# Reworked prologue schedule across all engines, separate scratch for the weight squares, and the flag sum moved to another PSUM bank

A Trainium2 kernel in raw Bass, reviewed for correctness before it was run.

## The reference

~~~python
import numpy as np
import jax
import jax.numpy as jnp
def _softmax(x, axis=-1):
    return jax.nn.softmax(x, axis=axis)
def _gelu(x):
    return jax.nn.gelu(x, approximate=True)
def _silu(x):
    return jax.nn.silu(x)
def _sigmoid(x):
    return jax.nn.sigmoid(x)
def _layernorm(x, axis=-1, eps=1e-05):
    m = jnp.mean(x, axis=axis, keepdims=True)
    v = jnp.var(x, axis=axis, keepdims=True)
    return (x - m) / jnp.sqrt(v + eps)
def _scatter_add(tgt, idx, src, axis=0):
    return tgt.at[idx].add(src)
def _segment_sum(src, seg, n):
    return jax.ops.segment_sum(src, seg, n)
kernel_name = 'mk_macaron_d1_jaxref_r8_67fd59'
def setup_inputs(seed: int=0):
    np.random.seed(seed)
    _w = jnp.asarray
    def _L0_attn_setup():
        import jax, jax.numpy as jnp
        import numpy as np
        K_FACTOR = 0.5
        key = jax.random.key(seed)
        k1, k2, k3, k4 = jax.random.split(key, 4)
        B, S, H, I = (1, 256, 512, 1376)
        x = jax.random.normal(k1, (B, S, H), dtype=jnp.float32)
        w_gate = jax.random.normal(k2, (I, H), dtype=jnp.float32) * 0.02
        w_up = jax.random.normal(k3, (I, H), dtype=jnp.float32) * 0.02
        w_down = jax.random.normal(k4, (H, I), dtype=jnp.float32) * 0.02
        return {'x': x, 'w_gate': w_gate, 'w_up': w_up, 'w_down': w_down}
    _L0_attn_in = _L0_attn_setup()
    def _L0_ffn_setup():
        import jax, jax.numpy as jnp
        import numpy as np
        BATCH, SEQ, D = (2, 256, 512)
        K, TOPK, RANK = (64, 16, 16)
        ALPHA = 32.0
        SCALING = ALPHA / RANK
        key = jax.random.key(seed)
        k1, k2, k3, k4 = jax.random.split(key, 4)
        x = jax.random.normal(k1, (BATCH, SEQ, D), dtype=jnp.float32)
        A = jax.random.normal(k2, (K, RANK, D), dtype=jnp.float32) * 0.02
        B = jax.random.normal(k3, (K, D, RANK), dtype=jnp.float32) * 0.02
        Wr = jax.random.normal(k4, (K, D), dtype=jnp.float32) * 0.02
        return {'x': x, 'A': A, 'B': B, 'Wr': Wr}
    _L0_ffn_in = _L0_ffn_setup()
    _d = {'L0_attn_x': _L0_attn_in['x'], 'L0_attn_w_gate': _L0_attn_in['w_gate'], 'L0_attn_w_up': _L0_attn_in['w_up'], 'L0_attn_w_down': _L0_attn_in['w_down'], 'L0_ffn_A': _L0_ffn_in['A'], 'L0_ffn_B': _L0_ffn_in['B'], 'L0_ffn_Wr': _L0_ffn_in['Wr']}
    _x0 = _d['L0_attn_x']
    _d['L0_attn_x'] = jax.random.normal(jax.random.fold_in(jax.random.key(seed), 1), (8, 256, 512), dtype=_x0.dtype)
    del _x0
    return _d
def reference(L0_attn_x, L0_attn_w_gate, L0_attn_w_up, L0_attn_w_down, L0_ffn_A, L0_ffn_B, L0_ffn_Wr):
    def _L0_attn_ref(x, w_gate, w_up, w_down):
        import jax, jax.numpy as jnp
        import numpy as np
        K_FACTOR = 0.5
        s = jax.nn.silu(jnp.einsum('bsh,ih->bsi', x, w_gate))
        B, S, I = s.shape
        k = int(K_FACTOR * I)
        _, idx = jax.lax.top_k(-jnp.abs(s), k)
        flat = s.reshape(B * S, I)
        rows = jnp.arange(B * S)[:, None]
        flat = flat.at[rows, idx.reshape(B * S, k)].set(0.0)
        s = flat.reshape(B, S, I)
        s = s * jnp.einsum('bsh,ih->bsi', x, w_up)
        return jnp.einsum('bsi,hi->bsh', s, w_down)
    def _L0_ffn_ref(x, A, B, Wr):
        import jax, jax.numpy as jnp
        import numpy as np
        BATCH, SEQ, D = (2, 256, 512)
        K, TOPK, RANK = (64, 16, 16)
        ALPHA = 32.0
        SCALING = ALPHA / RANK
        prefix = x.shape[:-1]
        xf = x.reshape(-1, x.shape[-1])
        N = xf.shape[0]
        scores = xf @ Wr.T
        top_vals, top_idx = jax.lax.top_k(scores, TOPK)
        gates = jax.nn.softmax(top_vals, axis=-1)
        G = jnp.zeros((N, K), xf.dtype).at[jnp.arange(N)[:, None], top_idx].set(gates)
        h = jnp.einsum('nd,krd->nkr', xf, A)
        out = jnp.einsum('nkr,kdr->nd', h * G[:, :, None], B)
        return (out * SCALING).reshape(*prefix, -1)
    x = L0_attn_x
    x = x + 0.5 * _L0_ffn_ref(_layernorm(x, axis=-1), L0_ffn_A, L0_ffn_B, L0_ffn_Wr)
    x = x + _L0_attn_ref(_layernorm(x, axis=-1), L0_attn_w_gate, L0_attn_w_up, L0_attn_w_down)
    x = x + 0.5 * _L0_ffn_ref(_layernorm(x, axis=-1), L0_ffn_A, L0_ffn_B, L0_ffn_Wr)
    return x
_drawn_inputs = setup_inputs
def setup_inputs(seed=0):
    import zlib
    import numpy as np
    out = dict(_drawn_inputs(seed))
    spreads = {}
    factors = {'L0_ffn_A': 2.862, 'L0_ffn_B': 2.707, 'L0_ffn_Wr': 3.135}
    for name, (base, spread) in spreads.items():
        noise = np.random.default_rng([zlib.crc32(name.encode()), seed]).standard_normal(out[name].shape)
        drawn = base * np.exp(spread * noise) if base else spread * noise
        out[name] = jnp.asarray(drawn.astype(out[name].dtype))
    for name, factor in factors.items():
        out[name] = (out[name] * factor).astype(out[name].dtype)
    return out
~~~

## The kernel before

This version passed the check below.

Parts that the change does not touch are left out, as marked.

~~~python
from contextlib import ExitStack
import concourse.bass as bass
from concourse import mybir
ALU = mybir.AluOpType
ACT = mybir.ActivationFunctionType
AX = mybir.AxisListType
F32 = mybir.dt.float32
F16 = mybir.dt.float16
BF16 = mybir.dt.bfloat16
I32 = mybir.dt.int32
P = 128
BANK = 512
EPS = 1e-5
TOPK = 16
NEG = -3.0e38
ROUNDS = 7
DAMP = (1.0, 0.9, 0.6, 0.5, 0.4, 0.4)
GUESS = 5.7715e-4
SPACING = 8.95e-7
LEAD = 5
TURNED = 2
SLOTS = 9
class Matrix:
    def __init__(self, name, chunks, width, per_piece, last_rows, at, bank):
        self.name, self.chunks, self.width = name, chunks, width
        self.pieces = []
# ... lines 27 to 39 left out
class Chain:
    def __init__(self, engine, sem):
        self.engine, self.sem, self.count = engine, sem, 0
    def __call__(self, instruction):
        instruction.then_inc(self.sem, 1)
        self.count += 1
        self.engine.wait_ge(self.sem, self.count)
def build(nc, x, w_r, w_a, w_b, w_g, w_u, w_d, out):
    N, D = x.shape
    KE, KR, I = w_r.shape[1], w_a.shape[1], w_g.shape[1]
    RANK = KR // KE
    NT = N // P
    DC, RC, IC = D // P, KR // P, -(-I // P)
    IPAD = IC * P
    LAST = I - (IC - 1) * P
    ZEROED = I // 2
    assert 2 * ZEROED == I and D == BANK and KR == 2 * BANK and NT > LEAD + 6
    XS = float(2 ** 10)
    GATE_S = 2.0 ** -15
    VAL_S = 2.0 ** -45
    AT_A = DC * KE
    AT_B = AT_A + DC * KR
    AT_G = AT_B + RC * D
    STAGE = AT_G + IC * D
    MR = Matrix("r", DC, KE, DC, P, 0, 7)
    MA = Matrix("a", DC, KR, 1, P, AT_A, 5)
    MB = Matrix("b", RC, D, 2, P, AT_B, 0)
    MG = Matrix("g", DC, I, 1, P, AT_G, 2)
    MU = Matrix("u", DC, I, 1, P, 0, 0)
    MD = Matrix("d", IC, D, 2, LAST, AT_G, 0)
    MATS = [MR, MA, MB, MG, MU, MD]
# ... lines 71 to 76 left out
    with ExitStack() as ctx:
        def sb(name, shape, dt):
            return ctx.enter_context(nc.sbuf_tensor(name, shape, dt))
        def sem(name):
            return ctx.enter_context(nc.semaphore(name))
        ps = ctx.enter_context(nc.psum_tensor("ps", [P, 8 * BANK], F32))
        def bank(b, n=BANK, lo=0):
            return ps[:, b * BANK + lo:b * BANK + lo + n]
        DOWN, COMB, WIDE, EXP, SCORE = 0, 1, 2, 5, 7
# ... lines 86 to 88 left out
        H = IPAD // 2
# ... lines 90 to 175 left out
        val_ready, flag_ready, flag_summed = sem("val_ready"), sem("flag_ready"), sem("flag_summed")
        flag_read = sem("flag_read")
        masked_ready = sem("masked_ready")
        v_hi_ready, v_lo_ready = sem("v_hi_ready"), sem("v_lo_ready")
        vt_hi_loaded, vt_lo_loaded = sem("vt_hi_loaded"), sem("vt_lo_loaded")
        x2_ready = sem("x2_ready")
        dve_chain, pool_chain = sem("dve_chain"), sem("pool_chain")
        def pieces_before(m):
            return sum(len(k.pieces) for k in MATS[:MATS.index(m)])
        def squares(m, n):
            one = xt_2[1].rearrange("p c t -> p (c t)") if m is MD else signs[:, :]
            two = keep[:, :]
            return [one, two][(pieces_before(m) + n) % 2].bitcast(BF16)
        def staged(m, c, n, rows):
            a = mem[0:rows, m.at + c * m.width:m.at + (c + n) * m.width]
            return a.rearrange("p (c w) -> p c w", c=n)
        def wait_low(engine, m, piece):
            engine.wait_ge(w_lo_made, pieces_before(m) + piece + 1)
        def slot(t):
            return slots[t % SLOTS]
        def uses(t):
            return 16 * (t // SLOTS + 1)
        FULL = NT - LEAD
        block = ctx.enter_context(nc.Block())
        @block.sync
        def _(sp):
            def load_x(t):
                if t >= SLOTS:
                    sp.wait_ge(stored[t % SLOTS], uses(t - SLOTS))
                elif t >= x_here:
                    wait_low(sp, MD, len(MD.pieces) - 1)
                sp.dma_start(slot(t), x[t * P:(t + 1) * P, :]).then_inc(x_loaded[t % SLOTS], 16)
            def load_w(m):
                for n, (c, k, rows) in enumerate(m.pieces):
                    src = dram[m.name][c * P:c * P + (k - 1) * P + rows, :]
                    sp.dma_start(staged(m, c, k, rows), src.rearrange("(c p) w -> p c w", c=k)
                                 ).then_inc(w_loaded[m.name][n], 16)
            def store(t):
                sp.wait_ge(added, number[3, t] + 1)
                sp.dma_start(out[t * P:(t + 1) * P, :], slot(t)).then_inc(stored[t % SLOTS], 16)
            def turn_x(j, t):
                sp.wait_ge(x_hi_ready[j], t + 1)
                sp.wait_ge(x_lo_ready[j], t + 1)
                if j == 2:
                    if t == 1:
                        sp.wait_ge(norm_summed, pieces_before(MD) + len(MD.pieces))
                    if t >= 2:
                        sp.wait_ge(up_done, t - 1)
                    dst = xt_2[t % 2]
                else:
                    k = number[j, t]
                    if k >= 2:
                        sp.wait_ge(expert_done, k - 1)
                    dst = xt_f[k % 2]
                sp.dma_start_transpose(dst[:, :, :], halves[j]).then_inc(xt_loaded[j], 16)
            def turn_p(k):
                if k >= 2:
                    sp.wait_ge(combined, k - 1)
                sp.wait_ge(p_hi_ready, k + 1)
                sp.dma_start_transpose(pt_hi[k % 2][:, :, :], p_hi[:, :]).then_inc(pt_hi_loaded, 16)
                sp.wait_ge(p_lo_ready, k + 1)
                sp.dma_start_transpose(pt_lo[k % 2][:, :, :], p_lo[:, :]).then_inc(pt_lo_loaded, 16)
            def turn_v(t):
                if t >= 1:
                    sp.wait_ge(down_done, t)
                sp.wait_ge(v_hi_ready, t + 1)
                sp.dma_start_transpose(vt_hi, v_hi).then_inc(vt_hi_loaded, 16)
                sp.wait_ge(v_lo_ready, t + 1)
                sp.dma_start_transpose(vt_lo, v_lo).then_inc(vt_lo_loaded, 16)
            def tile(d):
                turn_x(3, d)
                if d >= 1:
                    store(d - 1)
                turn_v(d + 1)
                turn_p(number[1, d + LEAD])
                turn_x(2, d + 3)
                if d + LEAD + 1 < NT:
                    turn_x(1, d + LEAD + 1)
                if d + SLOTS - 1 < NT:
                    load_x(d + SLOTS - 1)
                turn_p(number[3, d])
            load_x(0)
            load_w(MR)
            load_w(MA)
            load_x(1)
            load_x(2)
            turn_x(1, 2)
            load_x(3)
            turn_p(0)
            load_x(4)
            turn_p(1)
            turn_x(1, 3)
            load_x(5)
            load_x(6)
            turn_p(2)
            turn_x(2, 0)
            turn_p(3)
            turn_x(2, 1)
            turn_x(1, 4)
            turn_p(4)
            turn_x(2, 2)
            turn_x(1, 5)
            load_x(7)
            turn_v(0)
            for d in range(FULL):
                tile(d)
            for d in range(FULL, NT - 3):
                turn_x(3, d)
                store(d - 1)
                turn_v(d + 1)
                turn_p(number[3, d])
                turn_x(2, d + 3)
            turn_x(3, NT - 3)
            store(NT - 4)
# ... lines 290 to 299 left out
            for n in range(SLOTS):
                t = max(t for t in range(NT) if t % SLOTS == n)
                sp.wait_ge(stored[n], uses(t))
        @block.gpsimd
        def _(pool):
# ... lines 305 to 319 left out
            def aim(t):
                pool.wait_ge(mag_ready, t + 1)
                pool.tensor_scalar(thr, mag_sum, GUESS, None, ALU.mult).then_inc(thr_ready, 1)
                for n, damp in enumerate(DAMP):
                    link(pool.tensor_scalar(steps[:, n:n + 1], mag_sum, -SPACING / 2 * damp, None,
                                            ALU.mult))
            def search(t, n):
# ... lines 327 to 331 left out
                pool.tensor_scalar(thr, move, steps[:, n:n + 1], thr, ALU.mult, ALU.add
                                   ).then_inc(thr_ready, 1)
            def searches(t, *rounds):
                for n in rounds:
                    search(t, n)
            def tile(d):
# ... lines 338 to 343 left out
                searches(d + 2, 1, 2, 3, 4, 5)
            pool.memset(ones[:, :], 1.0).then_inc(const_made, 1)
            pool.memset(neg_half[:, :], -0.5).then_inc(const_made, 1)
            pool.memset(ident, 0.0).then_inc(const_made, 1)
# ... lines 348 to 355 left out
            for n in range(len(MG.pieces)):
                load_w(MG, n)
            rstd(1, 2)
            rstd(1, 3)
            wait_low(pool, MB, len(MB.pieces) - 1)
            for n in range(len(MU.pieces)):
                load_w(MU, n)
            rstd(2, 0)
            wait_low(pool, MG, len(MG.pieces) - 1)
            for n in range(len(MD.pieces)):
                load_w(MD, n)
            rstd(1, 4)
            rstd(2, 1)
            aim(0)
            searches(0, 0, 1, 2)
            rstd(2, 2)
            searches(0, 3, 4, 5)
            rstd(1, 5)
            aim(1)
            searches(1, 0, 1, 2, 3, 4, 5)
            for d in range(FULL):
                tile(d)
            for d in range(FULL, NT - 3):
                rstd(3, d)
                rstd(2, d + 3)
                aim(d + 2)
                searches(d + 2, 0, 1, 2, 3, 4, 5)
            rstd(3, NT - 3)
            aim(NT - 1)
            searches(NT - 1, 0, 1, 2, 3, 4)
            rstd(3, NT - 2)
            search(NT - 1, 5)
            rstd(3, NT - 1)
        @block.tensor
        def _(pe):
            def three(dst, m, k, cols, x_hi, x_lo, start, stop):
                w_hi, w_lo = hi[m.name][:, k, cols], lo[m.name][:, k, cols]
                pe.matmul(dst, x_hi, w_hi, start=start, stop=False)
                pe.matmul(dst, x_lo, w_hi, start=False, stop=False)
                return pe.matmul(dst, x_hi, w_lo, start=False, stop=stop)
            def norms(m, first=0, end=None):
                for n, (c, k, rows) in list(enumerate(m.pieces))[first:end]:
                    pe.wait_ge(squared, pieces_before(m) + n + 1)
                    sq = squares(m, n)
                    for q in range(k):
                        for b in m.blocks:
                            o, w = b * BANK, min(BANK, m.width - b * BANK)
                            mm = pe.matmul(bank(m.bank, w), ones[0:rows, :],
                                           sq[0:rows, q * m.width + o:q * m.width + o + w],
                                           start=c + q == 0 and b == m.blocks[0],
                                           stop=c + q == m.chunks - 1 and b == m.blocks[-1])
                    mm.then_inc(norm_summed, 1)
            def split_done(m, chunk):
                n = m.piece_of(chunk)
                pe.wait_ge(w_hi_made, pieces_before(m) + n + 1)
                wait_low(pe, m, n)
            def turn(t):
                pe.wait_ge(normed_ready[1], t + 1)
                if t:
                    pe.wait_ge(x_lo_ready[1], t)
                for c in range(DC):
                    mm = pe.transpose(bank(DOWN, P, c * P), normed[1][:, c * P:(c + 1) * P], ident)
                mm.then_inc(turned, 1)
            def experts(j, t, fresh=False, norms_of=None):
                k = number[j, t]
                x_hi = [xt_f[k % 2][:, c, :] for c in range(DC)]
                x_lo = [xt_f[k % 2][:, DC + c, :] for c in range(DC)]
                if j == 1 and t < TURNED:
                    pe.wait_ge(x_lo_ready[1], t + 1)
                else:
                    pe.wait_ge(xt_loaded[j], 16 * (t + 1 - (TURNED if j == 1 else 0)))
                if fresh:
                    split_done(MR, 0)
                if k:
                    pe.wait_ge(scores_read, k)
                for c in range(DC):
                    mm = three(bank(SCORE, KE), MR, c, slice(0, KE), x_hi[c], x_lo[c],
                               c == 0, c == DC - 1)
                mm.then_inc(scored, 1)
                if k:
                    pe.wait_ge(routed_ready, k)
                if fresh:
                    for c in range(DC):
                        split_done(MA, c)
                        for o in range(2):
                            mm = three(bank(EXP + o), MA, c, slice(o * BANK, (o + 1) * BANK),
                                       x_hi[c], x_lo[c], c == 0, c == DC - 1)
                else:
                    for o in range(2):
                        for c in range(DC):
                            mm = three(bank(EXP + o), MA, c, slice(o * BANK, (o + 1) * BANK),
                                       x_hi[c], x_lo[c], c == 0, c == DC - 1)
                        if o == 0 and norms_of is not None:
                            norms(norms_of)
                mm.then_inc(expert_done, 1)
            def combine(j, t, fresh=False):
                k = number[j, t]
                pe.wait_ge(pt_hi_loaded, 16 * (k + 1))
                pe.wait_ge(pt_lo_loaded, 16 * (k + 1))
                if k:
                    pe.wait_ge(added, k)
                for c in range(RC):
                    if fresh:
                        split_done(MB, c)
                    mm = three(bank(COMB), MB, c, slice(0, D), pt_hi[k % 2][:, c, :],
                               pt_lo[k % 2][:, c, :], c == 0, c == RC - 1)
                mm.then_inc(combined, 1)
            def wide(m, t, fresh=False):
                xt = xt_2[t % 2]
                for o in range(0, I, BANK):
# ... lines 466 to 471 left out
                return mm
            def gates(t, fresh=False):
                pe.wait_ge(xt_loaded[2], 16 * (t + 1))
                if t:
                    pe.wait_ge(val_ready, t)
                wide(MG, t, fresh).then_inc(gate_done, 1)
            def ups(t, fresh=False):
                pe.wait_ge(gate_ready, t + 1)
                wide(MU, t, fresh).then_inc(up_done, 1)
            def down(t):
                if t == 0:
                    split_done(MD, IC - 1)
                else:
                    pe.wait_ge(x2_ready, t)
                pe.wait_ge(vt_hi_loaded, 16 * (t + 1))
                pe.wait_ge(vt_lo_loaded, 16 * (t + 1))
                for c in range(IC):
                    mm = three(bank(DOWN), MD, c, slice(0, D), vt_hi[:, c, :], vt_lo[:, c, :],
                               c == 0, c == IC - 1)
                mm.then_inc(down_done, 1)
            def sum_flags(t, k):
                pe.wait_ge(scores_read, k + 1)
                pe.wait_ge(flag_ready, t + 1)
                pe.matmul(bank(SCORE, 1, KE), ones[:, :], flag[:, 0:1], start=True, stop=True
                          ).then_inc(flag_summed, 1)
            def tile(d):
                down(d)
                if d:
                    combine(3, d - 1)
                sum_flags(d + 1, number[1, d + LEAD] - 1)
                gates(d + 2)
                pe.wait_ge(flag_read, d + 2)
                experts(1, d + LEAD)
                ups(d + 2)
                experts(3, d)
                combine(1, d + LEAD)
            pe.wait_ge(const_made, 4)
            norms(MR)
            turn(0)
            norms(MA)
            turn(1)
            experts(1, 0, fresh=True)
            experts(1, 1, norms_of=MB)
            pe.wait_ge(scale_made, 3)
            experts(1, 2, norms_of=MG)
            combine(1, 0, fresh=True)
            experts(1, 3)
            combine(1, 1)
            norms(MU)
            pe.wait_ge(scale_made, 4)
            gates(0, fresh=True)
            pe.wait_ge(scale_made, 5)
            norms(MD, 0, 2)
            combine(1, 2)
            norms(MD, 2, 4)
            ups(0, fresh=True)
            norms(MD, 4, 6)
            experts(1, 4)
            combine(1, 3)
            gates(1)
            pe.wait_ge(scale_made, 6)
            sum_flags(0, 4)
            combine(1, 4)
            ups(1)
            pe.wait_ge(flag_read, 1)
            for d in range(FULL):
                tile(d)
            for d in range(FULL, NT - 3):
                down(d)
                combine(3, d - 1)
                sum_flags(d + 1, number[3, d] - 1)
                gates(d + 2)
                pe.wait_ge(flag_read, d + 2)
                experts(3, d)
                ups(d + 2)
            down(NT - 3)
            gates(NT - 1)
            combine(3, NT - 4)
            sum_flags(NT - 2, number[3, NT - 3] - 1)
            ups(NT - 1)
            pe.wait_ge(flag_read, NT - 1)
            experts(3, NT - 3)
            down(NT - 2)
            combine(3, NT - 3)
            sum_flags(NT - 1, number[3, NT - 2] - 1)
            pe.wait_ge(flag_read, NT)
            experts(3, NT - 2)
            down(NT - 1)
            combine(3, NT - 2)
            experts(3, NT - 1)
            combine(3, NT - 1)
        @block.scalar
        def _(act):
            def square(m, n):
                c, k, rows = m.pieces[n]
                turn = pieces_before(m) + n
                act.wait_ge(w_loaded[m.name][n], 16)
                if turn >= 2:
                    act.wait_ge(norm_summed, turn - 1)
                act.activation(
                    squares(m, n)[0:rows, 0:k * m.width].rearrange("p (c w) -> p c w", c=k),
                    staged(m, c, k, rows), ACT.Square).then_inc(squared, 1)
            def split_hi(m, n):
                c, k, rows = m.pieces[n]
                act.wait_ge(scale_made, MATS.index(m) + 1)
                act.activation(hi[m.name][0:rows, c:c + k, :], staged(m, c, k, rows), ACT.Copy,
                               scale=scale[m.name][0:rows, :]).then_inc(w_hi_made, 1)
            def turned_to_hi(t):
                act.wait_ge(turned, t + 1)
                act.activation(xt_f[t % 2][:, 0:DC, :],
                               bank(DOWN).rearrange("p (c t) -> p c t", c=DC), ACT.Copy
                               ).then_inc(x_hi_ready[1], 1)
            def x_to_hi(j, t):
                act.wait_ge(normed_ready[j], t + 1)
                before = t - (TURNED if j == 1 else 0)
                if before:
                    act.wait_ge(xt_loaded[j], 16 * before)
                act.activation(halves[j][:, 0:D], normed[j], ACT.Copy).then_inc(x_hi_ready[j], 1)
            def exps(k):
                act.wait_ge(max_ready, k + 1)
                act.activation(expd[:, :], scores[:, :], ACT.Exp, bias=neg_max, scale=unscale_r
                               ).then_inc(exp_ready, 1)
            def p_to_hi(k):
                act.wait_ge(routed_ready, k + 1)
                if k:
                    act.wait_ge(pt_hi_loaded, 16 * k)
                act.activation(p_hi[:, :], routed[:, :], ACT.Copy).then_inc(p_hi_ready, 1)
            def count(t, n):
                act.wait_ge(thr_ready, ROUNDS * t + n + 1)
                act.activation(signs[:, :], mags[t % 2], ACT.Sign, bias=thr, scale=-1.0,
                               accum_out=bal).then_inc(counted, 1)
            def tanh(t):
                act.wait_ge(gate_done, t + 1)
                if t:
                    act.wait_ge(val_ready, t)
                act.activation(gate, bank(WIDE, I), ACT.Tanh, scale=unscale_g
                               ).then_inc(tanh_ready, 1)
            def magnitude(t):
                act.wait_ge(gate_ready, t + 1)
                act.activation(mags[t % 2], gate, ACT.Abs, accum_out=mag_sum).then_inc(mag_ready, 1)
            def v_to_hi(t):
                act.wait_ge(masked_ready, t + 1)
                if t:
                    act.wait_ge(vt_hi_loaded, 16 * t)
                act.activation(v_hi, masked, ACT.Copy).then_inc(v_hi_ready, 1)
            def counts(t, *rounds):
                for n in rounds:
                    count(t, n)
            def tile(d):
                x_to_hi(3, d)
                v_to_hi(d + 1)
                tanh(d + 2)
                exps(number[1, d + LEAD])
                magnitude(d + 2)
                count(d + 2, 0)
                p_to_hi(number[1, d + LEAD])
                count(d + 2, 1)
                x_to_hi(2, d + 3)
                count(d + 2, 2)
                if d + LEAD + 1 < NT:
                    x_to_hi(1, d + LEAD + 1)
                count(d + 2, 3)
                exps(number[3, d])
                counts(d + 2, 4, 5)
                p_to_hi(number[3, d])
                count(d + 2, 6)
            square(MR, 0)
            square(MA, 0)
            turned_to_hi(0)
            for n in range(1, len(MA.pieces)):
                square(MA, n)
            split_hi(MR, 0)
            turned_to_hi(1)
            for n in range(len(MA.pieces)):
                split_hi(MA, n)
            x_to_hi(1, 2)
            exps(0)
            for n in range(len(MB.pieces)):
                square(MB, n)
            p_to_hi(0)
            square(MG, 0)
            exps(1)
            for n in range(1, len(MG.pieces)):
                square(MG, n)
            for n in range(len(MB.pieces)):
                split_hi(MB, n)
            p_to_hi(1)
            x_to_hi(1, 3)
            exps(2)
            for n in range(len(MG.pieces)):
                split_hi(MG, n)
            p_to_hi(2)
            x_to_hi(2, 0)
            exps(3)
            square(MU, 0)
            square(MU, 1)
            square(MU, 2)
            p_to_hi(3)
            square(MU, 3)
            square(MD, 0)
            square(MD, 1)
            for n in range(len(MU.pieces)):
                split_hi(MU, n)
            tanh(0)
            square(MD, 2)
            square(MD, 3)
            x_to_hi(2, 1)
            magnitude(0)
            count(0, 0)
            square(MD, 4)
            count(0, 1)
            square(MD, 5)
            x_to_hi(1, 4)
            count(0, 2)
            count(0, 3)
            exps(4)
            count(0, 4)
            p_to_hi(4)
            x_to_hi(2, 2)
            count(0, 5)
            split_hi(MD, 0)
            count(0, 6)
            for n in range(1, len(MD.pieces)):
                split_hi(MD, n)
            x_to_hi(1, 5)
            tanh(1)
            magnitude(1)
            count(1, 0)
            v_to_hi(0)
            counts(1, 1, 2, 3, 4, 5, 6)
            for d in range(FULL):
                tile(d)
# ... lines 704 to 733 left out
        def _(dve):
            link = Chain(dve, dve_chain)
            def make_scale(m):
                dve.wait_ge(norm_summed, pieces_before(m) + len(m.pieces))
                link(dve.tensor_reduce(norm2, bank(m.bank, min(BANK, m.width)), AX.X, ALU.max))
                link(dve.tensor_scalar(ints[:, 0:1], norm2.bitcast(I32), 23, None,
# ... lines 740 to 745 left out
                dve.tensor_scalar(scale[m.name].bitcast(I32), ints[:, 3:4], 23, None,
                                  ALU.logical_shift_left).then_inc(scale_made, 1)
                dve.wait_ge(scale_made, MATS.index(m) + 1)
            def make_unscale(dst, names, plus):
                total_exp = half_exp[names[0]]
                for n in names[1:]:
# ... lines 752 to 754 left out
                link(dve.tensor_scalar(dst.bitcast(I32), ints[:, 4:5], 23, None,
                                       ALU.logical_shift_left))
            def split_lo(m, n):
                c, k, rows = m.pieces[n]
                dve.wait_ge(w_hi_made, pieces_before(m) + n + 1)
                dve.scalar_tensor_tensor(
                    out=lo[m.name][0:rows, c:c + k, :], in0=staged(m, c, k, rows),
                    scalar=scale[m.name][0:rows, :], in1=hi[m.name][0:rows, c:c + k, :],
                    op0=ALU.mult, op1=ALU.subtract).then_inc(w_lo_made, 1)
            def split_all(m):
                for n in range(len(m.pieces)):
                    split_lo(m, n)
            def norm_stats(j, t):
# ... lines 768 to 771 left out
                else:
                    dve.wait_ge(x2_ready, t + 1)
                link(dve.bn_stats(stats[j][:, :], slot(t)))
                dve.bn_aggr(mv[j][:, :], stats[j][:, :]).then_inc(var_ready[j], 1)
            def norm_apply(j, t):
                dve.wait_ge(rstd_ready[j], t + 1)
                if j == 1 and 0 < t <= TURNED:
                    dve.wait_ge(turned, t)
                dve.tensor_scalar(normed[j], slot(t), mv[j][:, 0:1], rvar[j][:, 1:2],
                                  ALU.subtract, ALU.mult).then_inc(normed_ready[j], 1)
            def x_to_lo(j, t):
                dve.wait_ge(x_hi_ready[j], t + 1)
                before = t - (TURNED if j == 1 else 0)
# ... lines 785 to 788 left out
            def turned_to_lo(t):
                dve.wait_ge(x_hi_ready[1], t + 1)
                dve.tensor_tensor(xt_f[t % 2][:, DC:2 * DC, :],
                                  bank(DOWN).rearrange("p (c t) -> p c t", c=DC),
                                  xt_f[t % 2][:, 0:DC, :], ALU.subtract).then_inc(x_lo_ready[1], 1)
            def choose(k):
                dve.wait_ge(scored, k + 1)
                dve.tensor_copy(scores[:, :], bank(SCORE, KE)).then_inc(scores_read, 1)
                dve.wait_ge(scores_read, k + 1)
                link(dve.max(top_a, scores[:, :]))
                dve.tensor_scalar(neg_max, top_a[:, 0:1], unscale_r, -1.0, ALU.mult, ALU.mult
# ... lines 800 to 813 left out
            def apply_route(k):
                dve.wait_ge(expert_done, k + 1)
                dve.tensor_tensor(
# ... lines 817 to 819 left out
                    ALU.mult).then_inc(routed_ready, 1)
            def p_to_lo(k):
                dve.wait_ge(p_hi_ready, k + 1)
                if k:
# ... lines 824 to 832 left out
            def add_down(t):
                dve.wait_ge(down_done, t + 1)
                dve.scalar_tensor_tensor(out=slot(t), in0=bank(DOWN), scalar=unscale_m,
                                         in1=slot(t), op0=ALU.mult, op1=ALU.add
                                         ).then_inc(x2_ready, 1)
            def silu(t):
                dve.wait_ge(tanh_ready, t + 1)
                dve.scalar_tensor_tensor(out=gate, in0=gate, scalar=1.0, in1=bank(WIDE, I),
                                         op0=ALU.add, op1=ALU.mult).then_inc(gate_ready, 1)
            def gated(t):
                dve.wait_ge(gate_ready, t + 1)
                dve.wait_ge(up_done, t + 1)
# ... lines 845 to 872 left out
            def bisect(mag):
# ... lines 874 to 898 left out
                while s < I:
# ... lines 900 to 903 left out
                    s, src = 2 * s, 1 - src
                dve.tensor_scalar(run[1 - src], mag, exact, None, ALU.is_equal)
                dve.drain()
                dve.scalar_tensor_tensor(out=run[src], in0=run[src], scalar=b_off, in1=run[1 - src],
                                         op0=ALU.is_gt, op1=ALU.mult)
                dve.drain()
                dve.scalar_tensor_tensor(out=keep[:, :], in0=mag, scalar=exact, in1=run[src],
                                         op0=ALU.is_gt, op1=ALU.add)
                dve.drain()
                dve.tensor_tensor(masked[:, 0:I], val, keep[:, :], ALU.mult)
                dve.drain()
            def check(t):
                dve.wait_ge(flag_summed, t + 1)
                dve.tensor_copy(flagged, bank(SCORE, 1, KE)).then_inc(flag_read, 1)
                dve.wait_ge(flag_read, t + 1)
                bad = dve.value_load(flagged[0:1, :], min_val=0, max_val=P)
                with dve.If(bad != 0):
                    bisect(mags[t % 2])
                dve.memset(spare[:, 4:5], 0.0).then_inc(masked_ready, 1)
            def v_to_lo(t):
                dve.wait_ge(v_hi_ready, t + 1)
                if t:
                    dve.wait_ge(vt_lo_loaded, 16 * t)
                dve.tensor_tensor(v_lo, masked, v_hi, ALU.subtract).then_inc(v_lo_ready, 1)
            def tile(d):
                k1, k3 = number[1, d + LEAD], number[3, d]
                if d:
                    add_ffn(1, d + LEAD - 1)
# ... lines 932 to 947 left out
                if d + LEAD + 1 < NT:
                    norm_stats(1, d + LEAD + 1)
                p_to_lo(k1)
                x_to_lo(2, d + 3)
                if d + LEAD + 1 < NT:
                    norm_apply(1, d + LEAD + 1)
                    x_to_lo(1, d + LEAD + 1)
                gated(d + 2)
                choose(k3)
                route(k3)
                apply_route(k3)
                p_to_lo(k3)
            for j in range(8):
                link(dve.memset(evens[:, j:j + 1], 2.0 * j))
            if LAST < P:
                link(dve.memset(hi["d"][LAST:P, IC - 1, :], 0.0))
                link(dve.memset(lo["d"][LAST:P, IC - 1, :], 0.0))
            norm_stats(1, 0)
            norm_apply(1, 0)
            make_scale(MR)
            make_unscale(unscale_r, "r", 39)
            turned_to_lo(0)
            norm_stats(1, 1)
            norm_apply(1, 1)
            make_scale(MA)
            split_lo(MR, 0)
            turned_to_lo(1)
            norm_stats(1, 2)
            split_all(MA)
            norm_apply(1, 2)
            x_to_lo(1, 2)
            choose(0)
            route(0)
            apply_route(0)
            p_to_lo(0)
            norm_stats(1, 3)
            choose(1)
            make_scale(MB)
            make_unscale(unscale_f, "ab", -24)
            route(1)
            apply_route(1)
            norm_apply(1, 3)
            split_all(MB)
            make_scale(MG)
            make_unscale(unscale_g, "g", 38)
            p_to_lo(1)
            x_to_lo(1, 3)
            choose(2)
            route(2)
            apply_route(2)
            split_lo(MG, 0)
            split_lo(MG, 1)
            add_ffn(1, 0)
            norm_stats(2, 0)
            split_lo(MG, 2)
            norm_apply(2, 0)
            split_lo(MG, 3)
            p_to_lo(2)
            x_to_lo(2, 0)
            choose(3)
            route(3)
            apply_route(3)
            p_to_lo(3)
            norm_stats(1, 4)
            norm_apply(1, 4)
            add_ffn(1, 1)
            norm_stats(2, 1)
            make_scale(MU)
            norm_apply(2, 1)
            split_all(MU)
            x_to_lo(2, 1)
            silu(0)
            wait_low(dve, MU, len(MU.pieces) - 1)
            link(dve.memset(masked[:, I:IPAD], 0.0))
            add_ffn(1, 2)
            norm_stats(2, 2)
            x_to_lo(1, 4)
            gated(0)
            make_scale(MD)
            make_unscale(unscale_m, "gud", -83)
            choose(4)
            route(4)
            apply_route(4)
            norm_apply(2, 2)
            p_to_lo(4)
            x_to_lo(2, 2)
            add_ffn(1, 3)
            norm_stats(1, 5)
            norm_apply(1, 5)
            select(0)
            mask(0)
            split_all(MD)
            x_to_lo(1, 5)
            silu(1)
            check(0)
            v_to_lo(0)
            add_ffn(1, 4)
            gated(1)
            for d in range(FULL):
                tile(d)
            for d in range(FULL, NT - 3):
# ... lines 1049 to 1102 left out
def kernel(**inputs):
# ... lines 1104 to 1107 left out
    B, S, D = x.shape
    a, b = inputs["L0_ffn_A"], inputs["L0_ffn_B"]
    K, R, _ = a.shape
# ... lines 1111 to 1120 left out
    args = [nc.dram_tensor(k, v.shape, mybir.dt.from_np(v.dtype), kind="ExternalInput").ap()
            for k, v in arrays.items()]
    args.append(nc.dram_tensor("out", (B * S, D), F32, kind="ExternalOutput").ap())
# ... lines 1124 to 1127 left out
~~~

## The change

The version aims to shorten the start-up phase. Each weight matrix gets its own scratch area for its squares, in memory whose final contents are not there yet (`signs`, `hi["u"]`, `lo["u"]`, `hi["d"]`, `lo["d"]` and the front of `mem`), so the two-buffer wait on `norm_summed` goes away. The norm matmuls of `MB` and `MG` then stand earlier in the Tensor engine's order, and the prologue work of the Activation, Vector, Pool, Tensor and Sync engines is interleaved again around the norm matmuls. The exactness flag is summed in the `DOWN` bank, so the score bank no longer waits for `flag_read`.

~~~diff
--- before.py
+++ after.py
@@ -182,11 +182,14 @@
         dve_chain, pool_chain = sem("dve_chain"), sem("pool_chain")
         def pieces_before(m):
             return sum(len(k.pieces) for k in MATS[:MATS.index(m)])
         def squares(m, n):
-            one = xt_2[1].rearrange("p c t -> p (c t)") if m is MD else signs[:, :]
-            two = keep[:, :]
-            return [one, two][(pieces_before(m) + n) % 2].bitcast(BF16)
+            c, k, rows = m.pieces[n]
+            place = {"r": signs[:, :], "a": hi["u"], "b": lo["u"], "g": hi["d"], "u": lo["d"],
+                     "d": mem[:, 0:2 * IPAD]}[m.name]
+            if m.name in "abgu":
+                place = place.rearrange("p c w -> p (c w)")
+            return place.bitcast(BF16)[0:rows, c * m.width:(c + k) * m.width]
         def staged(m, c, n, rows):
             a = mem[0:rows, m.at + c * m.width:m.at + (c + n) * m.width]
             return a.rearrange("p (c w) -> p c w", c=n)
         def wait_low(engine, m, piece):
@@ -216,10 +219,8 @@
             def turn_x(j, t):
                 sp.wait_ge(x_hi_ready[j], t + 1)
                 sp.wait_ge(x_lo_ready[j], t + 1)
                 if j == 2:
-                    if t == 1:
-                        sp.wait_ge(norm_summed, pieces_before(MD) + len(MD.pieces))
                     if t >= 2:
                         sp.wait_ge(up_done, t - 1)
                     dst = xt_2[t % 2]
                 else:
@@ -258,21 +259,21 @@
             load_w(MR)
             load_w(MA)
             load_x(1)
             load_x(2)
+            load_x(3)
             turn_x(1, 2)
-            load_x(3)
+            load_x(4)
             turn_p(0)
-            load_x(4)
-            turn_p(1)
-            turn_x(1, 3)
             load_x(5)
             load_x(6)
+            turn_x(1, 3)
+            turn_p(1)
+            turn_x(2, 0)
             turn_p(2)
-            turn_x(2, 0)
+            turn_x(1, 4)
             turn_p(3)
             turn_x(2, 1)
-            turn_x(1, 4)
             turn_p(4)
             turn_x(2, 2)
             turn_x(1, 5)
             load_x(7)
@@ -366,11 +367,11 @@
                 load_w(MD, n)
             rstd(1, 4)
             rstd(2, 1)
             aim(0)
-            searches(0, 0, 1, 2)
+            searches(0, 0, 1)
             rstd(2, 2)
-            searches(0, 3, 4, 5)
+            searches(0, 2, 3, 4, 5)
             rstd(1, 5)
             aim(1)
             searches(1, 0, 1, 2, 3, 4, 5)
             for d in range(FULL):
@@ -400,9 +401,9 @@
                     for q in range(k):
                         for b in m.blocks:
                             o, w = b * BANK, min(BANK, m.width - b * BANK)
                             mm = pe.matmul(bank(m.bank, w), ones[0:rows, :],
-                                           sq[0:rows, q * m.width + o:q * m.width + o + w],
+                                           sq[:, q * m.width + o:q * m.width + o + w],
                                            start=c + q == 0 and b == m.blocks[0],
                                            stop=c + q == m.chunks - 1 and b == m.blocks[-1])
                     mm.then_inc(norm_summed, 1)
             def split_done(m, chunk):
@@ -431,8 +432,10 @@
                 for c in range(DC):
                     mm = three(bank(SCORE, KE), MR, c, slice(0, KE), x_hi[c], x_lo[c],
                                c == 0, c == DC - 1)
                 mm.then_inc(scored, 1)
+                if norms_of is not None:
+                    norms(norms_of)
                 if k:
                     pe.wait_ge(routed_ready, k)
                 if fresh:
                     for c in range(DC):
@@ -444,10 +447,8 @@
                     for o in range(2):
                         for c in range(DC):
                             mm = three(bank(EXP + o), MA, c, slice(o * BANK, (o + 1) * BANK),
                                        x_hi[c], x_lo[c], c == 0, c == DC - 1)
-                        if o == 0 and norms_of is not None:
-                            norms(norms_of)
                 mm.then_inc(expert_done, 1)
             def combine(j, t, fresh=False):
                 k = number[j, t]
                 pe.wait_ge(pt_hi_loaded, 16 * (k + 1))
@@ -482,26 +483,27 @@
                 if t == 0:
                     split_done(MD, IC - 1)
                 else:
                     pe.wait_ge(x2_ready, t)
+                pe.wait_ge(flag_read, t + 1)
                 pe.wait_ge(vt_hi_loaded, 16 * (t + 1))
                 pe.wait_ge(vt_lo_loaded, 16 * (t + 1))
                 for c in range(IC):
                     mm = three(bank(DOWN), MD, c, slice(0, D), vt_hi[:, c, :], vt_lo[:, c, :],
                                c == 0, c == IC - 1)
                 mm.then_inc(down_done, 1)
-            def sum_flags(t, k):
-                pe.wait_ge(scores_read, k + 1)
+            def sum_flags(t):
+                if t:
+                    pe.wait_ge(x2_ready, t)
                 pe.wait_ge(flag_ready, t + 1)
-                pe.matmul(bank(SCORE, 1, KE), ones[:, :], flag[:, 0:1], start=True, stop=True
+                pe.matmul(bank(DOWN, 1), ones[:, :], flag[:, 0:1], start=True, stop=True
                           ).then_inc(flag_summed, 1)
             def tile(d):
                 down(d)
                 if d:
                     combine(3, d - 1)
-                sum_flags(d + 1, number[1, d + LEAD] - 1)
+                sum_flags(d + 1)
                 gates(d + 2)
-                pe.wait_ge(flag_read, d + 2)
                 experts(1, d + LEAD)
                 ups(d + 2)
                 experts(3, d)
                 combine(1, d + LEAD)
@@ -511,51 +513,44 @@
             norms(MA)
             turn(1)
             experts(1, 0, fresh=True)
             experts(1, 1, norms_of=MB)
-            pe.wait_ge(scale_made, 3)
             experts(1, 2, norms_of=MG)
             combine(1, 0, fresh=True)
             experts(1, 3)
             combine(1, 1)
+            pe.wait_ge(scale_made, 4)
             norms(MU)
-            pe.wait_ge(scale_made, 4)
             gates(0, fresh=True)
+            combine(1, 2)
+            experts(1, 4)
+            ups(0, fresh=True)
             pe.wait_ge(scale_made, 5)
-            norms(MD, 0, 2)
-            combine(1, 2)
-            norms(MD, 2, 4)
-            ups(0, fresh=True)
-            norms(MD, 4, 6)
-            experts(1, 4)
+            norms(MD)
             combine(1, 3)
             gates(1)
+            combine(1, 4)
             pe.wait_ge(scale_made, 6)
-            sum_flags(0, 4)
-            combine(1, 4)
+            sum_flags(0)
             ups(1)
-            pe.wait_ge(flag_read, 1)
             for d in range(FULL):
                 tile(d)
             for d in range(FULL, NT - 3):
                 down(d)
                 combine(3, d - 1)
-                sum_flags(d + 1, number[3, d] - 1)
                 gates(d + 2)
-                pe.wait_ge(flag_read, d + 2)
+                sum_flags(d + 1)
                 experts(3, d)
                 ups(d + 2)
             down(NT - 3)
             gates(NT - 1)
             combine(3, NT - 4)
-            sum_flags(NT - 2, number[3, NT - 3] - 1)
+            sum_flags(NT - 2)
             ups(NT - 1)
-            pe.wait_ge(flag_read, NT - 1)
             experts(3, NT - 3)
             down(NT - 2)
             combine(3, NT - 3)
-            sum_flags(NT - 1, number[3, NT - 2] - 1)
-            pe.wait_ge(flag_read, NT)
+            sum_flags(NT - 1)
             experts(3, NT - 2)
             down(NT - 1)
             combine(3, NT - 2)
             experts(3, NT - 1)
@@ -563,15 +558,13 @@
         @block.scalar
         def _(act):
             def square(m, n):
                 c, k, rows = m.pieces[n]
-                turn = pieces_before(m) + n
                 act.wait_ge(w_loaded[m.name][n], 16)
-                if turn >= 2:
-                    act.wait_ge(norm_summed, turn - 1)
-                act.activation(
-                    squares(m, n)[0:rows, 0:k * m.width].rearrange("p (c w) -> p c w", c=k),
-                    staged(m, c, k, rows), ACT.Square).then_inc(squared, 1)
+                if m is MD and n == 0:
+                    wait_low(act, MU, len(MU.pieces) - 1)
+                act.activation(squares(m, n).rearrange("p (c w) -> p c w", c=k),
+                               staged(m, c, k, rows), ACT.Square).then_inc(squared, 1)
             def split_hi(m, n):
                 c, k, rows = m.pieces[n]
                 act.wait_ge(scale_made, MATS.index(m) + 1)
                 act.activation(hi[m.name][0:rows, c:c + k, :], staged(m, c, k, rows), ACT.Copy,
@@ -631,11 +624,11 @@
                 if d + LEAD + 1 < NT:
                     x_to_hi(1, d + LEAD + 1)
                 count(d + 2, 3)
                 exps(number[3, d])
-                counts(d + 2, 4, 5)
+                count(d + 2, 4)
                 p_to_hi(number[3, d])
-                count(d + 2, 6)
+                counts(d + 2, 5, 6)
             square(MR, 0)
             square(MA, 0)
             turned_to_hi(0)
             for n in range(1, len(MA.pieces)):
@@ -643,51 +636,54 @@
             split_hi(MR, 0)
             turned_to_hi(1)
             for n in range(len(MA.pieces)):
                 split_hi(MA, n)
+            square(MB, 0)
+            square(MB, 1)
             x_to_hi(1, 2)
+            square(MB, 2)
+            square(MB, 3)
             exps(0)
-            for n in range(len(MB.pieces)):
-                square(MB, n)
+            square(MG, 0)
+            square(MG, 1)
             p_to_hi(0)
-            square(MG, 0)
+            square(MG, 2)
+            square(MG, 3)
             exps(1)
-            for n in range(1, len(MG.pieces)):
-                square(MG, n)
             for n in range(len(MB.pieces)):
                 split_hi(MB, n)
+            x_to_hi(1, 3)
             p_to_hi(1)
-            x_to_hi(1, 3)
+            split_hi(MG, 0)
+            split_hi(MG, 1)
             exps(2)
-            for n in range(len(MG.pieces)):
-                split_hi(MG, n)
+            split_hi(MG, 2)
+            split_hi(MG, 3)
             p_to_hi(2)
+            exps(3)
             x_to_hi(2, 0)
-            exps(3)
-            square(MU, 0)
-            square(MU, 1)
-            square(MU, 2)
+            for n in range(len(MU.pieces)):
+                square(MU, n)
             p_to_hi(3)
-            square(MU, 3)
-            square(MD, 0)
-            square(MD, 1)
+            x_to_hi(1, 4)
             for n in range(len(MU.pieces)):
                 split_hi(MU, n)
             tanh(0)
-            square(MD, 2)
-            square(MD, 3)
             x_to_hi(2, 1)
+            square(MD, 0)
+            square(MD, 1)
             magnitude(0)
             count(0, 0)
+            square(MD, 2)
+            exps(4)
+            count(0, 1)
+            square(MD, 3)
+            count(0, 2)
+            p_to_hi(4)
             square(MD, 4)
-            count(0, 1)
+            count(0, 3)
             square(MD, 5)
-            x_to_hi(1, 4)
-            count(0, 2)
-            count(0, 3)
-            exps(4)
             count(0, 4)
-            p_to_hi(4)
             x_to_hi(2, 2)
             count(0, 5)
             split_hi(MD, 0)
             count(0, 6)
@@ -913,9 +909,9 @@
                 dve.tensor_tensor(masked[:, 0:I], val, keep[:, :], ALU.mult)
                 dve.drain()
             def check(t):
                 dve.wait_ge(flag_summed, t + 1)
-                dve.tensor_copy(flagged, bank(SCORE, 1, KE)).then_inc(flag_read, 1)
+                dve.tensor_copy(flagged, bank(DOWN, 1)).then_inc(flag_read, 1)
                 dve.wait_ge(flag_read, t + 1)
                 bad = dve.value_load(flagged[0:1, :], min_val=0, max_val=P)
                 with dve.If(bad != 0):
                     bisect(mags[t % 2])
@@ -958,11 +954,8 @@
                 apply_route(k3)
                 p_to_lo(k3)
             for j in range(8):
                 link(dve.memset(evens[:, j:j + 1], 2.0 * j))
-            if LAST < P:
-                link(dve.memset(hi["d"][LAST:P, IC - 1, :], 0.0))
-                link(dve.memset(lo["d"][LAST:P, IC - 1, :], 0.0))
             norm_stats(1, 0)
             norm_apply(1, 0)
             make_scale(MR)
             make_unscale(unscale_r, "r", 39)
@@ -971,73 +964,82 @@
             norm_apply(1, 1)
             make_scale(MA)
             split_lo(MR, 0)
             turned_to_lo(1)
+            split_lo(MA, 0)
             norm_stats(1, 2)
-            split_all(MA)
+            for n in range(1, len(MA.pieces)):
+                split_lo(MA, n)
             norm_apply(1, 2)
             x_to_lo(1, 2)
             choose(0)
             route(0)
             apply_route(0)
+            make_scale(MB)
+            make_unscale(unscale_f, "ab", -24)
+            choose(1)
             p_to_lo(0)
             norm_stats(1, 3)
-            choose(1)
-            make_scale(MB)
-            make_unscale(unscale_f, "ab", -24)
             route(1)
             apply_route(1)
             norm_apply(1, 3)
-            split_all(MB)
             make_scale(MG)
             make_unscale(unscale_g, "g", 38)
-            p_to_lo(1)
+            split_lo(MB, 0)
             x_to_lo(1, 3)
+            split_lo(MB, 1)
             choose(2)
+            split_lo(MB, 2)
+            split_lo(MB, 3)
             route(2)
             apply_route(2)
+            p_to_lo(1)
             split_lo(MG, 0)
-            split_lo(MG, 1)
             add_ffn(1, 0)
             norm_stats(2, 0)
+            split_lo(MG, 1)
+            norm_apply(2, 0)
             split_lo(MG, 2)
-            norm_apply(2, 0)
+            x_to_lo(2, 0)
             split_lo(MG, 3)
+            choose(3)
             p_to_lo(2)
-            x_to_lo(2, 0)
-            choose(3)
             route(3)
             apply_route(3)
-            p_to_lo(3)
             norm_stats(1, 4)
             norm_apply(1, 4)
             add_ffn(1, 1)
             norm_stats(2, 1)
+            x_to_lo(1, 4)
             make_scale(MU)
             norm_apply(2, 1)
+            p_to_lo(3)
             split_all(MU)
             x_to_lo(2, 1)
             silu(0)
-            wait_low(dve, MU, len(MU.pieces) - 1)
-            link(dve.memset(masked[:, I:IPAD], 0.0))
+            if LAST < P:
+                link(dve.memset(hi["d"][LAST:P, IC - 1, :], 0.0))
+                link(dve.memset(lo["d"][LAST:P, IC - 1, :], 0.0))
             add_ffn(1, 2)
             norm_stats(2, 2)
-            x_to_lo(1, 4)
-            gated(0)
-            make_scale(MD)
-            make_unscale(unscale_m, "gud", -83)
             choose(4)
             route(4)
             apply_route(4)
             norm_apply(2, 2)
             p_to_lo(4)
             x_to_lo(2, 2)
+            make_scale(MD)
+            make_unscale(unscale_m, "gud", -83)
+            link(dve.memset(masked[:, I:IPAD], 0.0))
+            gated(0)
             add_ffn(1, 3)
             norm_stats(1, 5)
             norm_apply(1, 5)
+            split_lo(MD, 0)
             select(0)
             mask(0)
-            split_all(MD)
+            for n in range(1, len(MD.pieces)):
+                split_lo(MD, n)
             x_to_lo(1, 5)
             silu(1)
             check(0)
             v_to_lo(0)
~~~

## The check

The check is the build for the chip, then a run in the instruction-level simulator with its race detector on. The run must end, and the outputs must be finite and agree with the reference within bounds. The ways it can end:

A. it passes
B. a data race: two accesses to the same memory (SBUF, PSUM or DRAM) that nothing orders, a PSUM bank conflict among them
C. a semaphore race: a wait that different increments can meet, or an increment or clear that is not ordered with a wait and can change what the wait sees
D. deadlock or hang: instructions wait on each other for ever, whether the build finds the cycle, the simulator stops, or the run times out
E. NaN or inf turns up in an output or on the way
F. wrong values: finite, but they differ from the reference by more than the check allows
G. a read of memory that was never written or still holds another tile's data, or an access out of bounds
H. the build refuses the kernel: no space, an operand or instruction that the hardware rules do not allow, or a check of the builder such as low-precision accumulation
I. the chip stops the program with an error

## The review, before the run

Sizes used: NT = 16, LEAD = 5, DC = 4, RC = 8, IC = 11, I = 1376, IPAD = 1408. Pieces: r 1, a 4, b 4, g 4, u 4, d 6, 23 in all.

**Square scratch: safe.**
- The a and b squares (4096 columns) fit `hi["u"]`/`lo["u"]` (5504). The g and u squares (5504) fit `hi["d"]`/`lo["d"]` (5632). The d squares need 5632 bf16, and `mem[:, 0:2 * IPAD]` gives exactly that.
- Each scratch area is overwritten only after a later `scale_made`, which implies its `norm_summed`.
- The row-96 memsets of `hi["d"]`/`lo["d"]` now follow `make_scale(MU)`, so the g and u squares have been read.
- `square(MD, 0)` waits for u's last low half. `masked` padding and `gated(0)` come after `make_scale(MD)`.
- `squared`, `w_hi_made` and `w_lo_made` still rise in MATS order.

**PSUM: safe.**
- Bank 0 takes MB, MU, MD and then the flag. `scale_made` 4, 5 and 6 separate these uses.
- `down(t)` waits for `flag_read`, and `sum_flags(t)` waits for `x2_ready`.
- Bank 2 is protected by `scale_made` 4 before `gates(0)`.

**Routing buffers in the Vector prologue: least trusted.** `routed` and `p_hi` are single buffers: `p_to_hi` uses `p_hi[:, :], routed[:, :]` for every k. The old order always ran `p_to_lo(k)` before `apply_route(k + 1)`. The new order is `route(2)`, `apply_route(2)`, `p_to_lo(1)`.
- `apply_route(2)` replaces `routed` before tile 1's low half is taken. `p_lo` for tile 1 becomes routed(2) − p_hi(1), a wrong value.
- `p_to_lo(1)` waits for `p_hi_ready` ≥ 2, which was already met before `apply_route(2)`. The shown waits therefore do not separate that write from the next Vector read. The Trainium skill's VectorE page says program order does not make such a read safe.
- There is also a cross-engine conflict. ACT's `p_to_hi(2)` overwrites `p_hi` once `routed_ready` ≥ 3 and `pt_hi_loaded` ≥ 32. The first comes from `apply_route(2)`, which precedes `p_to_lo(1)`. The second comes from `turn_p(1)`, which issues the high transpose before its `sp.wait_ge(p_lo_ready, k + 1)`. Neither implies that `p_to_lo(1)` has read `p_hi`.
- By then ACT has only `split_hi(MG, 2)` and `split_hi(MG, 3)` left before `p_to_hi(2)`, so the two accesses probably overlap as well as being unordered.
- ACT's own read in `p_to_hi(1)` is safe. It precedes `exps(2)`, whose result `route(2)` needs.

The other pairs hold: `p_to_lo(0)`, `p_to_lo(2)` and `p_to_lo(3)` each precede the next `apply_route`.

**Cycle shortly after.**
- ACT now runs `p_to_hi(2)`, `exps(3)`, `x_to_hi(2, 0)`. Vector runs `x_to_lo(2, 0)`, `split_lo(MG, 3)`, `choose(3)`.
- `exps(3)` waits for `max_ready` ≥ 4. Only three `choose` calls precede it, so it needs `choose(3)`, which produces the scores and `neg_max` it reads.
- `choose(3)` stands behind `x_to_lo(2, 0)`, which waits for `x_hi_ready[2]` ≥ 1. `x_to_hi(2, 0)` supplies that, and it stands behind `exps(3)`. The two engines would wait on each other for ever.
- The old order had `x_to_hi(2, 0)` before `exps(3)`, so it did not lock.

**Which comes first.** Everything up to `p_to_hi(2)` and `p_to_lo(1)` can run: `combine(1, 0)`, `turn_p(0)`, `turn_x(1, 3)` and `turn_p(1)` all have their waits met. Both conflicting `p_hi` accesses therefore execute before the engines lock. A detector that checks each access stops at the race. One that reports only after a finished run would show the hang instead.

**Other.** x loads 0 to 6 have no staging wait, as before. The Pool split of searches around `rstd(2, 2)` closes: `count(0, 2)` needs `thr_ready` 3, which search 1 supplies. Shapes and dtypes raise no build concern.

Chances: A 1%, B 62%, C 1%, D 31%, E 1%, F 2%, G 1%, H 1%, I 0%.

Forecast: B.

## The result

The version failed with a data race.

~~~text
RaceCondition: Single-core race (core 0)
READ(routed) without proper synchronization with prior op WRITE(routed) which is DVE instruction #99, but this READ is only synchronized with DVE instructions through #98.
Prior Instruction I-6889 : DVE TensorTensor wait:S[expert_done]>=3 out=[dt.float32@routed_set:[[1024, 128], [1, 1024]]] in=[dt.float32@ps_set+2560:[[4096, 128], [1, 1024]], dt.float32@weight_set:[[64, 128], [1, 64], [0, 16]]] op=AluOpType.mult  update:S[routed_ready]++1
Current Instruction I-6892 : DVE TensorTensor wait:S[pt_lo_loaded]>=16 out=[dt.float16@p_lo_set:[[1024, 128], [1, 1024]]] in=[dt.float32@routed_set:[[1024, 128], [1, 1024]], dt.float16@p_hi_set:[[1024, 128], [1, 1024]]] op=AluOpType.subtract  update:S[p_lo_ready]++1
~~~

## The repair

A later version passed the same check. Against the failing version:

~~~diff
--- before.py
+++ after.py
@@ -653,20 +653,20 @@
                 split_hi(MB, n)
             x_to_hi(1, 3)
             p_to_hi(1)
             split_hi(MG, 0)
             split_hi(MG, 1)
             exps(2)
             split_hi(MG, 2)
             split_hi(MG, 3)
             p_to_hi(2)
+            x_to_hi(2, 0)
             exps(3)
-            x_to_hi(2, 0)
             for n in range(len(MU.pieces)):
                 square(MU, n)
             p_to_hi(3)
             x_to_hi(1, 4)
             for n in range(len(MU.pieces)):
                 split_hi(MU, n)
             tanh(0)
             x_to_hi(2, 1)
             square(MD, 0)
@@ -984,21 +984,21 @@
             norm_apply(1, 3)
             make_scale(MG)
             make_unscale(unscale_g, "g", 38)
             split_lo(MB, 0)
             x_to_lo(1, 3)
             split_lo(MB, 1)
             choose(2)
             split_lo(MB, 2)
             split_lo(MB, 3)
+            p_to_lo(1)
             route(2)
             apply_route(2)
-            p_to_lo(1)
             split_lo(MG, 0)
             add_ffn(1, 0)
             norm_stats(2, 0)
             split_lo(MG, 1)
             norm_apply(2, 0)
             split_lo(MG, 2)
             x_to_lo(2, 0)
             split_lo(MG, 3)
             choose(3)
~~~

## Which parts matter

Each of these was run through the same check:

- only the part of the repair at lines 662 to 663 (from `exps(3)`) of the failing version: failed with a data race, as before
- only the part of the repair at lines 993 to 995 (from `route(2)`) of the failing version: deadlocked ("DeadlockException: Deadlock detected! / simulate(): machine quiescent with 43 timeline(s) still parked — deadlock: /   core 0 I-2146: parked on DeviceAcquire { device: Engine { engine: PE, component: WAIT_STAGE }, role: OTHER, parts: DeviceParts { mask: 65535, mode: 0 } }")

## Why

**The fault.** It lies in the Vector engine's prologue, where the change wrote this order:

`route(2)`
`apply_route(2)`
`p_to_lo(1)`

`routed`, `p_hi` and `p_lo` are single buffers reused by every routing pass. `apply_route(k)` writes `routed`, and `p_to_lo(k)` must subtract `p_hi` from that same pass's `routed`. With the new order, pass 2 overwrites `routed` before pass 1 has taken its low half. The version before had `p_to_lo(1)` well ahead of `apply_route(2)`.

**How the message comes about.** The prior instruction waits for `expert_done` >= 3. `apply_route(k)` waits for `k + 1`, so this is `apply_route(2)`, which the tool calls Vector instruction #99. The current instruction writes `p_lo` and waits for `pt_lo_loaded` >= 16, one completed low transpose, which fits k = 1. It is therefore `p_to_lo(1)`, the next routing step in the code.

Its visible wait is `dve.wait_ge(p_hi_ready, k + 1)`, here >= 2. `p_to_hi(1)` supplies that after `routed_ready` >= 2, which is `apply_route(1)`'s increment. Nothing in `p_to_lo(1)` waits for the third increment of `routed_ready`, so instruction #99 is not covered.

In the normal order, `p_to_lo(k)` after `apply_route(k)`, the path through the Activation engine covers it. `apply_route(k)` raises `routed_ready`, `p_to_hi(k)` waits for it and raises `p_hi_ready`, and `p_to_lo(k)` waits for that. The misplaced call was one pass behind, so its waits pointed at the previous pass.

**The repair.** Moving `p_to_lo(1)` ahead of `route(2)` removes the fault. The read now sees pass 1's `routed`, ordered through `p_hi_ready` >= 2. This is a cure, not a silencing: a wait on `routed_ready` >= 3 would have ordered the two accesses but left pass 1's `p_lo` formed from pass 2's `routed`.

The same move also closes a second pairing. In the failing order, `p_to_hi(2)` could overwrite `p_hi` once `apply_route(2)` had finished and pass 1's high transpose had landed, with nothing ensuring that `p_to_lo(1)` had read it. No run reported that pair.

**The other hunk.** Swapping `exps(3)` and `x_to_hi(2, 0)` has nothing to do with the race: applied alone, it failed with the race as before. It is still needed. The Vector move alone deadlocked, and adding the swap passed.

In code order, the Activation engine of the failing version has `exps(3)` and then `x_to_hi(2, 0)`. The Vector engine has `x_to_lo(2, 0)`, `split_lo(MG, 3)`, `choose(3)`.
- `exps(3)` waits for `max_ready` >= 4, which reads as `choose(3)`'s increment.
- `choose(3)` stands behind `x_to_lo(2, 0)`, which waits for `x_hi_ready[2]` >= 1.
- `x_to_hi(2, 0)` raises that, and it stands behind `exps(3)`.

The rest of the change needed no correction: the new square scratch, the flag sum in the `DOWN` bank and the other reorderings stand as they are in the version that passed.

**Not settled.** The deadlock message names only a parked Tensor engine instruction, so the cycle above rests on the code and on the swap curing it. The increment of `max_ready` is among the omitted lines. What synchronizes the read through #98 is not printed, and whether the detector would also have objected to `p_hi` is not run.

## On a chip

Yes: by the code, `p_lo` for pass 1 would be formed mostly or wholly from pass 2's `routed`, a wrong value, and the Trainium skill's page "VectorE: DVE Perf Modes" measures that a Vector read right after a Vector write, with no semaphore between, can see stale data. The separate wait cycle would by the code also stop the engines on a chip; neither was run on one.

## The review in hindsight

The review was right. The deciding step compared the new order `route(2)`, `apply_route(2)`, `p_to_lo(1)` with the old one and worked out that `p_to_lo(1)` waits for `p_hi_ready` >= 2, "already met before `apply_route(2)`". That is the pair of accesses in the tool's message.

It also found the `exps(3)` / `x_to_hi(2, 0)` cycle from the code, and the run with only the Vector move did deadlock.

One choice of emphasis could be better, though the step is sound by the code. "Both conflicting `p_hi` accesses therefore execute before the engines lock" argues from the cross-engine `p_hi` pair. The tool stopped at the read of `routed`. The `routed` pair was the stronger ground: both instructions are on one engine, both lie ahead of `x_to_lo(2, 0)` in its order, and no timing between engines enters.

## What to carry to other kernels

When calls in an engine's stream are reordered, list every single-buffered tile and check that each consumer of pass k still stands before the producer of pass k + 1, and that a wait (or, on one engine, an explicit drain) orders the two. A wait counted for pass k says nothing about a later write by the same engine, and on VectorE program order alone does not make a read after a write safe. Then check each pair of engines for crossed orders: if one engine runs a then b and the other needs b's result before it makes what a waits for, they lock. One fault can hide another, as the race here hid the deadlock.
